# A change to a kernel

A Trainium2 kernel in raw Bass. Each change is traced through the code before it is run; then its result is given, and at the end why.

## The inputs

From the reference program:

~~~python
kernel_name = 'mk_flamingo_gated_d1_seqx_r4_3bbf6c'
~~~

The reference program's inputs, by name, type and shape:

~~~text
x: float32 [16, 256, 256]
ctx_1024: float32 [16, 256, 256]
g_xattn: float32 [1]
g_ffn: float32 [1]
L0_xattn_Wq: float32 [256, 256]
L0_xattn_bq: float32 [256]
L0_xattn_Wk: float32 [256, 256]
L0_xattn_bk: float32 [256]
L0_xattn_Wv: float32 [256, 256]
L0_xattn_bv: float32 [256]
L0_xattn_Wo: float32 [256, 256]
L0_xattn_bo: float32 [256]
L0_ffn_w_router: float32 [256, 8]
L0_ffn_w1: float32 [8, 256, 512]
L0_ffn_w3: float32 [8, 256, 512]
L0_ffn_w2: float32 [8, 512, 256]
L0_ffn_ws1: float32 [256, 512]
L0_ffn_ws3: float32 [256, 512]
L0_ffn_ws2: float32 [512, 256]
~~~

## The kernel

This version passes the check below. Parts that the changes do not touch are left out, as marked.

~~~python
from contextlib import ExitStack
import numpy as np
import concourse.bass as bass
from concourse import mybir
F32 = mybir.dt.float32
F32R = mybir.dt.float32r
I32 = mybir.dt.int32
U32 = mybir.dt.uint32
ALU = mybir.AluOpType
ACT = mybir.ActivationFunctionType
AX = mybir.AxisListType.X
P = 128
NB, L, E = 16, 256, 256
H, D = 16, 16
NX, HID = 8, 512
TC = L // P
EC = E // P
FC = HID // P
NTOK = NB * L
R = 3
RV = 4
RX = 7
RC = 2
AHEAD = 4
W_ORDER = (1, 0, 2, 3)
PAIRS = H // 2
HALF = PAIRS // 2
LATE = 2
ROWS = 64
GAP = ROWS // D
MROW = ROWS - 1
WP = 3
X2_PARTS = 4
PVW = 32
TR = 256
TS = TR // P
REG = NTOK + 2 * TR
NT = (2 * NTOK) // TR + 2 * NX
NR = NT + 1
assert NT - (2 * NTOK) // TR == NB
MIX_FROM = 2
EARLY = 6
WALL = (NX,) + tuple(range(NX))
SHARED = 2
SPLIT_AT = NB - 3
LAST_X = NB - AHEAD
BIAS_AT = {LAST_X: (LAST_X - 1, LAST_X), LAST_X + 1: (NB - 3, NB - 2, NB - 1)}
WSZ = 2 * EC * HID + FC * E
W3O, W2O = EC * HID, 2 * EC * HID
NST = NTOK // P
NS = NTOK // TR
XW = E + 1
QD = 32
FQ = E // (P // QD)
C_ID, C_UP, C_ONE, C_MROW = 0, P, 2 * P, 3 * P
C_EB = C_MROW + 1
C_TRI = C_EB + NX
C_THR = C_TRI + NX * NX
NTHR = NTOK // TR + 1
C_TI = C_THR + NTHR
C_MH = C_TI + NR
C_PAD = C_MH + 1
C_T2 = C_PAD + 1
C_T3 = C_T2 + NST
CW = C_T3 + NST
T_ROW, T_B, T_E, T_Z = 0, NR, NR + NX, NR + 2 * NX
T_N, T_L3, T_L1, T_L2 = T_Z + NX, T_Z + NX + 1, T_Z + NX + 2, T_Z + NX + 3
TW = T_L2 + 1
# ... lines 69 to 83 left out
def moved(e, sem, value):
    if isinstance(value, int) and value <= 0:
        return
    e.wait_ge(sem, value)
class Batch:
    def __init__(self, b):
        self.b = b
        self.slot = b % R
        self.turn = b // R
        self.v_slot = b % RV
        self.x_slot = b % RX
        self.c_slot = b % RC
    def n(self, per=1, k=0):
        return self.b * per + k
def build(nc, x, ctxT, gates, wT, bqk, bv, bo, wr, wall, cst, out):
    with ExitStack() as keep:
        def sem(name):
            return keep.enter_context(nc.semaphore(name))
        def sb(stack, name, shape, dt=F32):
            return stack.enter_context(nc.sbuf_tensor(name, shape, dt))
        qk_d = nc.dram_tensor("qk_d", (R, 8, P, L), F32, kind="Internal").ap()
        xs_d = nc.dram_tensor("xs_d", (NX * REG, XW), F32, kind="Internal").ap()
        yd = nc.dram_tensor("y_d", (2 * NTOK + P, E), F32, kind="Internal").ap()
        xT_d = nc.dram_tensor("xT_d", (NB, P, EC * L), F32, kind="Internal").ap()
        x2_d = nc.dram_tensor("x2_d", (NB, P, TC * E), F32, kind="Internal").ap()
        K = sb(keep, "consts", [P, CW])
# ... lines 110 to 113 left out
        acc = sb(keep, "mask_total", [P, TC, NX], F32R)
        counters = sb(keep, "counters", [P, 2, P], F32R)
        wraw = sb(keep, "w_raw", [P, WSZ])
        w_h0 = sb(keep, "w_h0", [P, WSZ], F32R)
# ... lines 118 to 124 left out
            wt_h = sb(a, "wt_h", [P, 3, EC, E], F32R)
# ... lines 126 to 211 left out
        SS = keep.enter_context(nc.psum_tensor("bank_ss", [P, 1024], F32))
        SM = keep.enter_context(nc.psum_tensor("bank_sm", [P, 1024], F32))
        bank = [SS[:, 0:512], SS[:, 512:1024], SM[:, 0:512], SM[:, 512:1024]]
        bank += [keep.enter_context(nc.psum_tensor(f"bank{i}", [P, 512], F32)) for i in range(4, 8)]
        T2, T0, T1 = bank[5], bank[6], bank[7]
        OT = [bank[4][:, 0:L], bank[4][:, L:2 * L]]
        V_RAMP, Q_RAMP = bank[4], T1
        mT_p, lg_p, rk_p = T0[0:H, 0:L], T1[:, 0:TC * NX], T2[:, 0:TC * NX]
        rk_tail = bank[4][:, 0:TC * NX]
        lg_tail = T2[:, TC * NX:2 * TC * NX]
        first_mT = (mT[0:2 * HALF, :], oT_h[0:2 * HALF, 0, :])
        psX, psY, psH1, psH3 = bank[4], bank[5], bank[2:4], bank[0:2]
# ... lines 224 to 238 left out
        x2_ok = sem("x2_ok"); xn2_ok = sem("xn2_ok"); x2_st = sem("x2_st"); xT_st = sem("xT_st")
        xn2T_ps = sem("xn2T_ps"); xn2T_ok = sem("xn2T_ok"); lg_ps = sem("lg_ps"); lgc_ok = sem("lgc_ok"); pos_ok = sem("pos_ok"); lgd_ok = sem("lgd_ok")
        ex_ok = sem("ex_ok"); oh_ok = sem("oh_ok"); rk_ps = sem("rk_ps"); slot_ok = sem("slot_ok")
        sc_done = [sem(f"sc_done{k}") for k in range(2)]; acc_ok = sem("acc_ok")
# ... lines 243 to 252 left out
        def iterations(e, one):
            for i in range(-AHEAD, NB):
                one(i)
        def by_scalar(batch):
            return batch.b < NB - 3
        def among_first(batch, n):
            return batch.b < n
        def exp_bank(b, pv):
            return SM if b == NB - 1 and pv % 2 or b == NB - 2 and pv == PAIRS - 1 else SS
        def q_bank(A):
            return Q_RAMP if among_first(A, R) else T2
        def max_bank(b, p):
            return SS if b == 0 and p % 2 else SM
        def late_pair(C, S, p):
            return (S, PAIRS - LATE + p) if p < LATE else (C, p - LATE)
        def parts(rows_d, first, n):
            return rows_d[bass.ds(first, n), :].rearrange("(t p) d -> p t d", p=P)
        def clear_behind(e, lists, done):
            for k in lists:
                z = e.value_load(tab[0:1, T_Z + k:T_Z + k + 1], min_val=0, max_val=NX * REG - 2 * TR)
                e.dma_start(xs_d[bass.ds(z, 2 * TR), :].rearrange("(t p) d -> p t d", p=P),
                            zero[:, :].unsqueeze(1).to_broadcast([P, 2 * TS, XW])).then_inc(done, 16)
        def mixed_at(j):
            first = max(0, 2 * (j - EARLY - MIX_FROM))
            return range(first, min(NB - 1, first + 2) if EARLY + MIX_FROM <= j < NB else first) if j < NB else range(NB - 1, NB)
        def part(i):
            return slice(i * WSZ // WP, (i + 1) * WSZ // WP)
        def stage(i, ahead):
            return Batch(i + ahead) if 0 <= i + ahead < NB else None
        @block.sync
        def _(sp):
            def load_x(n):
                moved(sp, var1_ok, n.n(1, -1))
                sp.dma_start(x_s[n.x_slot][:, :, :], x[bass.ds(n.b, 1)].rearrange("b (t p) d -> p (b t) d", p=P)).then_inc(x_in[n.b % 2], 16)
            def load_c(n):
                moved(sp, ch_ok, n.n())
                moved(sp, cl_ok, n.n())
                sp.dma_start(c_s[:, :, :], ctxT[bass.ds(n.b, 1)].rearrange("b (c p) t -> p (b c) t", p=P)).then_inc(c_in, 16)
# ... lines 291 to 293 left out
            def load_weights(w):
                sp.dma_start(wt_raw[:, w, :], wT[w].rearrange("p c n -> p (c n)")).then_inc(wt_in[w], 16)
# ... lines 296 to 307 left out
            sp.dma_start(wr_s[:, :, :], wr).then_inc(few_in, 16)
            def half_out(A, side):
                for high, done, st in ((0, (qH_ok, kH_ok)[side], high_st[side]), (2, (ql_ok, kl_ok)[side], low_st[side])):
                    moved(sp, st, A.n(16))
                    sp.wait_ge(done, A.n(1, 1))
                    c8 = 4 * side + high
                    sp.dma_start(qk_d[A.slot, c8:c8 + 2].rearrange("c p t -> p c t"), qk_s[:, c8:c8 + 2, :].bitcast(F32)).then_inc(st, 16)
            def terms_in(F, side):
                if among_first(F, R):
                    sp.wait_ge((q_zero, k_init)[side][F.b], 1)
                for st, terms, c8 in ((high_st[side], ((1, 2), (0, 1))[side], 4 * side), (low_st[side], ((0,), (2,))[side], 4 * side + 2)):
                    sp.wait_ge(st, F.n(16, 16))
                    rows = qk_d[F.slot, c8:c8 + 2].rearrange("c p t -> (c p) t").rearrange("(s j) t -> j s t", j=2 * D)
                    for term in terms:
                        dst = (q4, k4)[side][F.slot][term:P:GAP, :, :]
                        sp.dma_start(dst.bitcast(F32), rows).then_inc(stk[F.slot], 16)
            def max_rows(C):
                sp.wait_ge(mT_ok, C.n(1, 2))
                for par in range(2):
                    row = ROWS * par + MROW
                    sp.dma_start(q4[C.slot][row:row + 1, :, :].bitcast(F32), mT[par:H:2, :].bitcast(F32)).then_inc(mrow, 16)
            def first_rows(half):
                sp.wait_ge(mT_ok, half + 1)
                for par in range(2):
                    row = ROWS * par + MROW
                    sp.dma_start(q4[0][row:row + 1, HALF * half:HALF * half + HALF, :].bitcast(F32),
                                 first_mT[half][par:2 * HALF:2, :].bitcast(F32)).then_inc((first_mrow, mrow)[half], 16)
            def one(i):
# ... lines 336 to 338 left out
                if Eb and Eb.b > R:
                    load_c(Eb)
                if S3:
                    store_turned(S3)
                if F and not among_first(F, R):
                    sp.wait_ge(ss_ps, F.n(PAIRS, -(R - 1) * PAIRS))
                    terms_in(F, 1)
                    terms_in(F, 0)
                if A:
                    half_out(A, 1)
                if S2:
                    store_x2(S2)
                if X:
                    load_x(X)
                if A:
                    half_out(A, 0)
                if i == NB - 2:
                    load_shared(0)
                    load_shared(1)
            def load_tile(r):
                for fg in range(P // QD):
                    sp.dma_start(xq[QD * fg:QD * (fg + 1), :, :],
                                 xs_d[bass.ds(r, TR), FQ * fg:FQ * (fg + 1)].rearrange("(t p) d -> p t d", p=QD)).then_inc(xg_in, 16)
            def load_shared(j, done=None):
                moved(sp, xl_ok, j - 1 if done is None else done)
                sp.wait_ge(xT_st, min(NB, j + 1) * 16)
                sp.dma_start(xsT[j % 2][:, :, :].rearrange("p c t -> p (c t)"), xT_d[j]).then_inc(xs_in[j % 2], 16)
            def store_turned(b):
                sp.wait_ge(xn2T_ok, b.n(1, 1))
                sp.dma_start(xT_d[b.b], xn2T[:, :, :].rearrange("p c t -> p (c t)")).then_inc(xT_st, 16)
            def store_x2(b):
                sp.wait_ge(x2_ok, b.n(1, 1))
                moved(sp, x2_st, b.n(16))
                sp.dma_start(x2_d[b.b], x2_s[:, :, :].rearrange("p t d -> p (t d)")).then_inc(x2_st, 16)
            b0, b1, b2 = (Batch(k) for k in range(R))
            load_c(b1)
            load_x(b2)
            half_out(b0, 1)
            terms_in(b0, 1)
            load_c(b2)
            half_out(b0, 0)
            load_x(Batch(3))
            terms_in(b0, 0)
            half_out(b1, 1)
            load_c(Batch(3))
            terms_in(b1, 1)
            half_out(b1, 0)
            load_x(Batch(4))
            terms_in(b1, 0)
            first_rows(0)
            half_out(b2, 1)
            half_out(b2, 0)
            first_rows(1)
            terms_in(b2, 1)
            terms_in(b2, 0)
            for i in range(NB):
                one(i)
            store_turned(Batch(NB - 3))
            load_shared(2)
            store_x2(Batch(NB - 2))
            store_turned(Batch(NB - 2))
            load_shared(3)
            store_x2(Batch(NB - 1))
            load_shared(4)
            store_turned(Batch(NB - 1))
            load_shared(5)
            sp.wait_ge(ends_ok, 1)
            clear_behind(sp, (0,), z_first)
            sp.wait_ge(sc_done[0], NB * 32)
            sp.wait_ge(sc_done[1], NB * 32)
            sp.wait_ge(z_first, 16)
            load_tile(0)
            clear_behind(sp, (1, 2), z_done)
            sp.wait_ge(xt_ok, EARLY + 1)
            load_tile(TR)
            sp.wait_ge(tab_ok, 1)
            total = sp.value_load(tab[0:1, T_N:T_N + 1], min_val=2 * NX, max_val=NT)
            sp.wait_ge(z_done, 16 * 2)
            def tile_row(u):
                return sp.value_load(tab[0:1, bass.ds(u, 1)], min_val=0, max_val=NX * REG - TR)
            def load_routed(u):
                r = tile_row(u)
                sp.wait_ge(xt_ok, u + EARLY)
                load_tile(r)
            def load_rows(u):
                r = tile_row(u)
                moved(sp, y_st, u * 32)
                sp.dma_start(to[:, :].unsqueeze(2), parts(xs_d, r, TR)[:, :, E:XW].bitcast(I32), allow_slow_non_contiguous=True).then_inc(to_in, 16)
            load_routed(2)
            load_shared(EARLY)
# ... lines 429 to 446 left out
            def store_out(b):
                sp.wait_ge(mix_ok, b + 1)
                sp.dma_start(parts(out, b * TR, TR), o_o[b % 2][:, :, :]).then_inc(o_st[b % 2], 16)
# ... lines 450 to 462 left out
        @block.tensor
        def _(pe):
            def three(out, lhs, rhs, n, first=True, last=True):
                r = None
                for k in range(n):
                    (ah, al), (bh, bl) = lhs(k), rhs(k)
                    pe.matmul(out, ah, bh, start=first and k == 0, stop=False)
                    pe.matmul(out, al, bh, start=False, stop=False)
                    r = pe.matmul(out, ah, bl, start=False, stop=last and k == n - 1)
                return r
            def weights(batch, w):
                if among_first(batch, 1):
                    pe.wait_ge(wtl_ok, W_ORDER.index(w) + 1)
            def half_up(p, ps, off, done):
                for f in range(FC):
                    def weights(k):
                        at = slice(off + k * HID + f * P, off + k * HID + (f + 1) * P)
                        return w_h[p][:, at], w_l[p][:, at]
                    r = three(ps[f // 2][:, f % 2 * TR:(f % 2 + 1) * TR], weights,
                              lambda k: (xg_h[:, k, :], xg_l[:, k, :]), EC)
                r.then_inc(done, 1)
            def up1(g, p):
                pe.wait_ge(xl_ok, g + 1)
                moved(pe, sg_ok, g)
                half_up(p, psH1, 0, h1_ps)
            def up3(g, p):
                moved(pe, g_ok, g)
                half_up(p, psH3, W3O, h3_ps)
            def down(g, p):
                pe.wait_ge(gl_ok, g + 1)
                pe.wait_ge(y_ok, g + 1)
                for t in range(TS):
                    r = three(psY[:, t * E:(t + 1) * E], lambda k: (gT_h[:, k, t * P:(t + 1) * P], gT_l[:, k, t * P:(t + 1) * P]),
                              lambda k: (w_h[p][:, W2O + k * E:W2O + (k + 1) * E],
                                         w_l[p][:, W2O + k * E:W2O + (k + 1) * E]), FC)
                r.then_inc(w2_ps, 1)
            def keep_warm(at, n):
                for k in range(n):
                    pe.matmul(at, wt_h[:, 1, 0, 0:P], wt_h[:, 1, :, :].rearrange("p c n -> p (c n)"), start=True, stop=True)
            def scores_to_exp(V, pv):
                if pv == 0 and V.b == 0:
                    pe.wait_ge(first_mrow, 32)
                if pv == (0 if V.b else HALF):
                    pe.wait_ge(mrow, V.n(32, 32))
                moved(pe, exp_ok, V.n(PAIRS, pv - (V.b * PAIRS + pv > (NB - 1) * PAIRS - 2)))
                for par in range(2):
                    for half in range(TC):
                        own = slice(ROWS * par, ROWS * par + ROWS)
                        r = pe.matmul(exp_bank(V.b, pv)[:, par * 512 + half * L:par * 512 + (half + 1) * L],
                                      k4[V.slot][own, pv, half * P:(half + 1) * P], q4[V.slot][own, pv, :],
                                      start=True, stop=True)
                r.then_inc(ss_ps, 1)
            def scores_to_max(B, p):
                if p == 0:
                    pe.wait_ge(stk[B.slot], B.turn * 96 + 96)
                moved(pe, mx_ok, B.n(PAIRS, p - (among_first(B, 1) or B.b == 1 and p == 0)))
                if among_first(B, 1) and p == 1:
                    pe.wait_ge(gbo_ok, 1)
                for par in range(2):
                    for half in range(TC):
                        own = slice(ROWS * par, ROWS * par + MROW)
                        r = pe.matmul(max_bank(B.b, p)[:, par * 512 + half * L:par * 512 + (half + 1) * L],
                                      q4[B.slot][own, p, half * P:(half + 1) * P], k4[B.slot][own, p, :],
                                      start=True, stop=True)
                r.then_inc(sm_ps, 1)
            def values(V, g):
                if g == 0:
                    if among_first(V, RV):
                        pe.wait_ge(v_init, V.b + 1)
                    pe.wait_ge(vr_ok, max(R, V.n(1, 1)))
                pe.wait_ge(exp_ok, V.n(PAIRS, 2 * g + 2))
                moved(pe, ot_ok, V.n(4, g))
                for kc in range(TC):
                    for i in range(4):
                        h = 4 * g + i
                        r = pe.matmul(OT[g % 2][PVW * i:PVW * (i + 1), :], v_s[V.v_slot][:, kc, h, :],
                                      pT[:, h % 8, kc * L:(kc + 1) * L], start=kc == 0, stop=kc == TC - 1)
                r.then_inc(pv_ps, 1)
            def transposes(bnk, src, done):
                for ic in range(EC):
                    for t in range(TC):
                        r = pe.transpose(bnk[:, ic * L + t * P:ic * L + (t + 1) * P],
                                         src[:, t, ic * P:(ic + 1) * P], ident)
                r.then_inc(done, 1)
            def attention_rows(S):
                pe.wait_ge(ot_ok, S.n(4, 4))
                for qc in range(TC):
                    for g in range(4):
                        r = pe.transpose((T0, T1)[qc][:, g * P:(g + 1) * P], oT_s[S.b % 2][:, g, qc * P:(qc + 1) * P], ident)
                    r.then_inc(oq_ps, 1)
            def project(bnk, w, oc, src_h, src_l, done):
                three(bnk[:, oc * L:(oc + 1) * L],
                      lambda k: (wt_h[:, w, k, oc * P:(oc + 1) * P], wt_l[:, w, k, oc * P:(oc + 1) * P]),
                      lambda k: (src_h[:, k, :], src_l[:, k, :]), EC).then_inc(done, 1)
            def project_rows(bnk, t, src_h, src_l, high, rest, done):
                three(bnk[:, t * E:(t + 1) * E],
                      lambda k: (src_h[:, k, t * P:(t + 1) * P], src_l[:, k, t * P:(t + 1) * P]),
                      lambda k: (high[:, k, :], rest[:, k, :]), EC).then_inc(done, 1)
            def turn_max(C, S2):
                pe.wait_ge(mx_ok, C.n(PAIRS, PAIRS))
                if S2:
                    pe.wait_ge(oTl_ok, S2.n(1, 1))
                else:
                    moved(pe, xnTl_ok, min(NB, C.n(1, 3)))
                for qc in range(TC):
                    r = pe.transpose(mT_p[:, qc * P:(qc + 1) * P], mx[C.slot][:, qc, :], ident)
                r.then_inc(mT_ps, 1)
            def turn_first(half):
                pe.wait_ge(mx_ok, HALF * half + HALF)
                moved(pe, mT_ok, half)
                for qc in range(TC):
                    r = pe.transpose(T0[0:2 * HALF, qc * P:(qc + 1) * P], mx[0][:, qc, 2 * HALF * half:2 * HALF * (half + 1)], ident)
                r.then_inc(mT_ps, 1)
            def turn_out(S):
                pe.wait_ge(o_ok, S.n(1, 1))
                transposes(T0, o_s, oT_ps)
            def project_out(S2):
                weights(S2, 3)
                pe.wait_ge(oTl_ok, S2.n(1, 1))
                for t in range(TC):
                    project_rows(T1, t, oT_h, oT_l, wo_h, wo_l, op_ps)
            def turn_norm(S2):
                pe.wait_ge(xn2_ok, S2.n(1, 1))
                pe.wait_ge(x2_ok, S2.n(1, 1))
                transposes(T1, xn2_s[S2.slot][:, :, 0:E], xn2T_ps)
            def logits(S3, at):
                if among_first(S3, 1):
                    pe.wait_ge(few_in, 64)
                pe.wait_ge(xn2T_ok, S3.n(1, 1))
                for t in range(TC):
                    for k in range(EC):
                        r = pe.matmul(at[:, t * NX:(t + 1) * NX], xn2T[:, k, t * P:(t + 1) * P],
                                      wr_s[:, k, :], start=k == 0, stop=k == EC - 1)
                r.then_inc(lg_ps, 1)
            def rank(S3, at):
                pe.wait_ge(oh_ok, S3.n(1, 1))
                moved(pe, acc_ok, S3.n())
                if among_first(S3, 1):
                    pe.wait_ge(count_ok, 1)
                upper, ones = counters[:, 0, :], counters[:, 1, :]
                pe.matmul(at, ones, acc[:, :, :].rearrange("p t e -> p (t e)"), start=True, stop=False)
                r = pe.matmul(at, upper, msk[:, :, :].rearrange("p t e -> p (t e)"), start=False, stop=True)
                r.then_inc(rk_ps, 1)
            def one(i):
                A, B, C, S, S2, S3 = (stage(i, k) for k in (3, 1, 0, -1, -2, -3))
                for p in range(PAIRS):
                    V, pv = late_pair(C, S, p)
                    if V:
                        scores_to_exp(V, pv)
                    if B and among_first(B, 1) and p == 0:
                        keep_warm(SS[:, 0:512], 4)
                    if B and among_first(B, 1) and p == HALF + 1:
                        pe.wait_ge(xnTl_ok, A.n(1, 1))
                        turn_first(0)
                    if B:
                        scores_to_max(B, p)
                    if p == 0 and C and among_first(C, 1):
                        turn_first(1)
                    if p == 0 and C and not among_first(C, 1):
                        turn_max(C, S2)
                    if p == 0 and S3 and by_scalar(S3):
                        turn_norm(S3)
                    if p == 0 and S:
                        values(S, 2)
                    if p == 1 and S3:
                        logits(S3, lg_p)
                    if p == 1 and A:
                        pe.wait_ge(cl_ok, A.n(1, 1))
                        if among_first(A, R):
                            moved(pe, kh_ok, A.n())
                        else:
                            pe.wait_ge(vr_ok, A.n())
                        weights(A, 1)
                        for oc in range(EC):
                            project(T2, 1, oc, c_h[A.c_slot], c_l[A.c_slot], k_ps)
                    if p == 2 and S:
                        values(S, 3)
                    if p == 2 and A:
                        pe.wait_ge(xn_ok, A.n(1, 1))
                        if C:
                            pe.wait_ge(mT_ok, C.n(1, 2))
                        if S2:
                            pe.wait_ge(oTl_ok, S2.n(1, 1))
                        else:
                            moved(pe, xnTl_ok, A.n())
                        if A.b == 0:
                            pe.wait_ge(k_in, 16)
                        transposes(T0, xn_s, xnT_ps)
                    if p == 3 and A and among_first(A, R):
                        weights(A, 2)
                        moved(pe, vr_ok, A.n())
                        for t in range(TC):
                            project_rows(V_RAMP, t, c_h[A.c_slot], c_l[A.c_slot], wt_h[:, 2], wt_l[:, 2], v_ps)
                    if p == 3 and S2:
                        if S3:
                            pe.wait_ge(lgc_ok, S3.n(1, 1))
                        project_out(S2)
                    if p == 3 and S3:
                        if A:
                            pe.wait_ge(kh_ok, A.n(1, 1))
                        else:
                            pe.wait_ge(vr_ok, NB)
                        rank(S3, rk_p)
                    if p == 4 and C:
                        values(C, 0)
                    if p == 5 and S:
                        if A:
                            pe.wait_ge(xnTl_ok, A.n(1, 1))
                        elif S2:
                            pe.wait_ge(oTl_ok, S2.n(1, 1))
                        if S2:
                            pe.wait_ge(x2_ok, S2.n(1, 1))
                        if among_first(S, 1):
                            pe.wait_ge(gbo_ok, 1)
                        if C:
                            pe.wait_ge(mT_ok, C.n(1, 2))
                        attention_rows(S)
                    if p == 5 and A:
# ... lines 681 to 685 left out
                        if S3:
                            pe.wait_ge(pos_ok, S3.n(1, 1))
                        weights(A, 0)
                        for oc in range(EC):
# ... lines 690 to 694 left out
                    if p == 7 and A and not among_first(A, R):
                        pe.wait_ge(qh_ok, A.n(1, 1))
                        for t in range(TC):
                            project_rows(T2, t, c_h[A.c_slot], c_l[A.c_slot], wt_h[:, 2], wt_l[:, 2], v_ps)
                    if p == 7 and A and A.b == 0:
                        pe.wait_ge(few_in, 64)
                        pe.wait_ge(wt_in[3], 16)
                        for k in range(EC):
                            r = pe.matmul(SS[:, 512:512 + E], bv_s[:, k, :], wt_raw[:, 3, k * E:(k + 1) * E], start=k == 0, stop=k == EC - 1)
                        r.then_inc(bo_ps, 1)
                    if p == 7 and S2:
# ... lines 706 to 732 left out
            pe.wait_ge(vr_ok, NB)
            pe.wait_ge(pos_ok, NB - 3)
            pe.wait_ge(lgc_ok, x14.n(1, 1))
            down(0, SHARED)
# ... lines 737 to 742 left out
            for g in range(3, EARLY):
                up1(g, SHARED)
                if g == 3:
                    pe.wait_ge(acc_ok, NB)
                    pe.matmul(T0[:, 0:NX], counters[:, 1, :], acc[:, 0, :], start=True, stop=True).then_inc(cnt_ps, 1)
                up3(g, SHARED)
                down(g - 1, SHARED)
            def tile(g, p, before):
                up1(g, p)
                up3(g, p)
                down(g - 1, before)
            def value(column, k, least, most):
                return pe.value_load(tab[0:1, bass.ds(k + column, 1)], min_val=least, max_val=most)
            def expert(k, p, before, tb, ends):
                pe.wait_ge(w_ok, k * WP + 2 * WP)
                tile(tb, p, before)
                te = ends if isinstance(ends, list) else [value(T_E, k + i, EARLY + 2, EARLY + NT) for i in range(ends)]
                with pe.Fori(tb + 1, te[0]) as g:
                    tile(g, p, p)
                return te
# ... lines 763 to 795 left out
        def _(act):
            act.sem_inc(y_ok, 1)
            def high_weights(w):
                act.wait_ge(wt_in[w], 16)
                act.activation(wt_h[:, w, :, :] if w < 3 else wo_h[:, :, :], wt_raw[:, w, :].rearrange("p (c n) -> p c n", c=EC), ACT.Copy).then_inc(wth_ok, 1)
            def high_context(Eb):
                act.wait_ge(c_in, Eb.n(16, 16))
                moved(act, v_ps, Eb.n(2, -2 * (RC - 1)))
                act.activation(c_h[Eb.c_slot][:, :, :], c_s[:, :, :], ACT.Copy).then_inc(ch_ok, 1)
            def clear_k(i):
                act.activation(k4[i][:, :, :], K[:, C_MROW:C_MROW + 1].unsqueeze(2).to_broadcast([P, H // 2, L]), ACT.Copy).then_inc(k_init[i], 1)
            def clear_q(i):
                act.activation(q4[i][:, :, :], zero[:, 0:1].unsqueeze(2).to_broadcast([P, H // 2, L]), ACT.Copy).then_inc(q_zero[i], 1)
# ... lines 809 to 812 left out
            def probs(V, pv):
                if pv == 0 and among_first(V, 1):
                    act.wait_ge(wtl_ok, 4)
                    act.wait_ge(bo_ps, 1)
                act.wait_ge(ss_ps, V.n(PAIRS, pv + 1))
                moved(act, pv_ps, V.n(4, pv // 2 - 1))
                act.activation(pT[:, 2 * (pv % 4):2 * (pv % 4) + 2, :].rearrange("p h t -> p (h t)"),
                               exp_bank(V.b, pv)[:, :], ACT.Exp, scale=D ** -0.5).then_inc(exp_ok, 1)
            def head_out(V, g):
                if V:
                    act.wait_ge(pv_ps, V.n(4, g + 1))
                    moved(act, oq_ps, V.n(2, -2))
                    act.activation(oT_s[V.b % 2][:, g, :], OT[g % 2], ACT.Copy).then_inc(ot_ok, 1)
            def from_bank(dst, bnk, ps, b, used, count, done):
                act.wait_ge(ps, b.n(1, 1))
                moved(act, used, count)
                act.activation(dst[:, :, :], bnk[:, :].rearrange("p (c t) -> p c t", c=EC), ACT.Copy).then_inc(done, 1)
            def first_max(half):
                act.wait_ge(mT_ps, half + 1)
                act.activation(first_mT[half], T0[0:2 * HALF, 0:L], ACT.Copy, scale=-1.0).then_inc(mT_ok, 1)
            def out_high(S):
                from_bank(oT_h, T0, oT_ps, S, op_ps, S.n(2), oTh_ok)
            def norm(S2):
                act.wait_ge(shift2_ok, S2.n(1, 1))
                moved(act, sc_done[1], S2.n(32, 32 - R * 32))
                for t in range(TC):
                    r = act.activation(xn2_s[S2.slot][:, t, 0:E], x2_s[:, t, :], ACT.Identity, bias=shift2[:, t:t + 1], scale=rstd2[:, t:t + 1])
                r.then_inc(xn2_ok, 1)
            def norm_out(S3):
                moved(act, xT_st, S3.n(16))
                from_bank(xn2T, T1, xn2T_ps, S3, lg_ps, S3.n(), xn2T_ok)
            def router_exp(S3):
                act.wait_ge(lgd_ok, S3.n(1, 1))
                act.activation(ex[S3.slot][:, :, :], lgd[S3.slot][:, :, :], ACT.Exp).then_inc(ex_ok, 1)
            def one(i):
# ... lines 848 to 862 left out
                def before(p):
                    if p == 0 and F:
                        act.wait_ge(v_ps, F.n(2, 2))
                        moved(act, pv_ps, F.n(4, -4 * (RV - 1)))
                        act.activation(v_s[F.v_slot][:, :, :, 0:D], (V_RAMP if among_first(F, R) else T2)[:, :].rearrange("p (t h d) -> p t h d", t=TC, h=H),
                                       ACT.Copy).then_inc(vr_ok, 1)
                    if p == 0 and C and among_first(C, 1):
                        first_max(1)
                    if p == 0 and C and not among_first(C, 1):
                        act.wait_ge(mT_ps, C.n(1, 2))
                        act.wait_ge(first_mrow, 32)
                        moved(act, mrow, C.n(32))
                        act.activation(mT[:, :], mT_p, ACT.Copy, scale=-1.0).then_inc(mT_ok, 1)
                    if p == HALF + 1 and i == -1:
                        first_max(0)
                    if p == 1:
                        head_out(S, 2)
                    if p == 2 and A:
                        q_or_k(1, T2, k_ps, 0)
                    if p == 3:
                        head_out(S, 3)
                    if p == (2 if A and A.b == 0 else 3) and A:
                        from_bank(xnT_h, T0, xnT_ps, A, q_ps, A.n(2), xnTh_ok)
                    if p == 5:
                        head_out(C, 0)
                    if p == 6 and A:
                        q_or_k(0, q_bank(A), q_ps, 0)
                    if p == 7:
                        head_out(C, 1)
                    if p == 7 and S:
                        out_high(S)
                def behind(p):
                    if p == 0 and S3:
                        norm_out(S3)
                    if p == 2 and A:
                        q_or_k(1, T2, k_ps, 1)
                    if p == 4 and Eb:
                        if Eb.b > 0:
# ... lines 901 to 926 left out
                if A and among_first(A, 1):
                    act.wait_ge(few_in, 64)
                    act.activation(gate[:, :], gt[:, :], ACT.Tanh).then_inc(gate_ok, 1)
                    act.activation(counters[:, :, :].rearrange("p n q -> p (n q)"), K[:, C_UP:C_UP + 2 * P], ACT.Copy).then_inc(count_ok, 1)
            def x_high_shared(j, g):
                act.wait_ge(xs_in[j % 2], 16 * (j // 2) + 16)
                moved(act, h3_ps, g)
                act.activation(xg_h[:, :, :], xsT[j % 2][:, :, :], ACT.Copy).then_inc(xh_ok, 1)
            def x_high_routed(g):
                act.wait_ge(xt_ok, g + 1)
                act.wait_ge(h3_ps, g)
                act.activation(xg_h[:, :, :], psX[:, :].rearrange("p (c t) -> p c t", c=EC), ACT.Copy).then_inc(xh_ok, 1)
            def silu(g):
                act.wait_ge(h1_ps, g + 1)
                moved(act, g_ok, g)
                for n in range(2):
                    r = act.activation(sg[:, 2 * n:2 * n + 2, :].rearrange("p f t -> p (f t)"), psH1[n][:, :], ACT.Silu)
                r.then_inc(sg_ok, 1)
            def g_high(g):
                act.wait_ge(g_ok, g + 1)
                moved(act, w2_ps, g)
                act.activation(gT_h[:, :, :], gg[:, :, :], ACT.Copy).then_inc(gh_ok, 1)
            def y_early(g):
                act.wait_ge(w2_ps, g + 1)
                act.activation(ysh[:, g, :], psY[:, :], ACT.Copy).then_inc(y_ok, 1)
            def y_before(g, sent):
                act.wait_ge(w2_ps, g)
                moved(act, y_st, sent * 32)
                act.activation(y_s[:, :, :].rearrange("p t d -> p (t d)"), psY[:, :], ACT.Copy).then_inc(y_ok, 1)
# ... lines 956 to 1021 left out
        def _(v):
            seen = {"k": 0}
            def mark(ins):
                seen["k"] += 1
                ins.then_inc(chain, 1)
            def settle(apart=False):
                v.wait_ge(chain, seen["k"])
                if apart:
                    v.memset(spare_v[:, :], 0.0)
            def link(ins):
                mark(ins)
                settle()
# ... lines 1034 to 1036 left out
            def clear_q(i):
                v.tensor_copy(q4[i][:, :, :], zero[:, 0:1].unsqueeze(2).to_broadcast([P, H // 2, L])).then_inc(q_zero[i], 1)
            def clear_k(i):
                v.tensor_copy(k4[i][:, :, :], K[:, C_MROW:C_MROW + 1].unsqueeze(2).to_broadcast([P, H // 2, L])).then_inc(k_init[i], 1)
            def clear_v(i):
                v.memset(v_s[i][:, :, :, D:D + 1], 1.0)
                v.memset(v_s[i][:, :, :, D + 1:PVW], 0.0).then_inc(v_init, 1)
            def weights_low(first, count):
                for n, w in list(enumerate(W_ORDER))[first:first + count]:
                    v.wait_ge(wth_ok, n + 1)
                    rest, high = (wt_l[:, w], wt_h[:, w]) if w < 3 else (wo_l[:, :, :], wo_h[:, :, :])
                    v.tensor_tensor(rest, wt_raw[:, w, :].rearrange("p (c n) -> p c n", c=EC), high.bitcast(F32), ALU.subtract).then_inc(wtl_ok, 1)
            def scale_gates():
                v.wait_ge(gate_ok, 1)
                link(v.tensor_scalar(gsc[:, 0:1], gate[:, 1:2], 1.0 / 3.0, None, ALU.mult))
                link(v.tensor_scalar(gsc[:, 1:2], gate[:, 1:2], 2.0 / 3.0, None, ALU.mult))
            def out_bias():
                v.wait_ge(bo_ps, 1)
                v.wait_ge(few_in, 64)
                link(v.tensor_tensor(gbo[:, :], SS[:, 512:512 + E], gbo[:, :], ALU.add))
                v.tensor_scalar(gbo[:, :], gbo[:, :], gate[:, 0:1], None, ALU.mult).then_inc(gbo_ok, 1)
            def bank_chunks(bnk):
                return bnk[:, :].rearrange("p (c t) -> p c t", c=EC)
# ... lines 1060 to 1062 left out
            def low(dst, ps, high):
                return v.tensor_tensor(dst, ps, high.bitcast(F32), ALU.subtract)
            def stats(src, st):
                for t in range(TC):
                    r = v.bn_stats(st[:, t, :], src[:, t, :])
                mark(r)
            def mean_and_variance(st, mv):
                settle(apart=True)
                for t in range(TC):
                    r = v.bn_aggr(mv[:, t, :], st[:, t, :])
                mark(r)
            def add_eps(mv, done):
                settle()
                if mv is bmv2:
                    v.tensor_scalar(mean2[:, :], mv[:, :, 0], -1.0, None, ALU.mult)
                v.tensor_scalar(mv[:, :, 1], mv[:, :, 1], 1e-5, None, ALU.add).then_inc(done, 1)
            def row_max(B, p):
                v.wait_ge(sm_ps, B.n(PAIRS, p + 1))
                if p == 0:
                    moved(v, mT_ps, B.n(1, 2 - R))
                v.tensor_reduce(mx[B.slot][:, :, :].rearrange("p t (q r) -> p r t q", r=2)[:, :, :, p],
                                max_bank(B.b, p)[:, :].rearrange("p (r t k) -> p r t k", r=2, t=TC), AX, ALU.max).then_inc(mx_ok, 1)
            def best_two(S3, at):
                v.wait_ge(lg_ps, S3.n(1, 1))
                for t in range(TC):
                    r = v.max(m8[:, t, :], at[:, t * NX:(t + 1) * NX])
                link(r)
                for t in range(TC):
                    r = v.max_index(top[:, t, :], m8[:, t, :], at[:, t * NX:(t + 1) * NX])
                r.then_inc(lgc_ok, 1)
                moved(v, ex_ok, S3.n(1, 1 - R))
                v.tensor_tensor(lgd[S3.slot][:, :, :], m8[:, :, :], m8[:, :, 0:1].to_broadcast([P, TC, NX]), ALU.subtract).then_inc(lgd_ok, 1)
            def masks(S3):
                v.wait_ge(lgc_ok, S3.n(1, 1))
                link(v.tensor_tensor(oh[:, :, :, :],
                                     K[:, C_TI:C_TI + NX].unsqueeze(1).unsqueeze(1).to_broadcast([P, TC, 2, NX]),
                                     top[:, :, 0:2].unsqueeze(3).to_broadcast([P, TC, 2, NX]), ALU.is_equal))
                link(v.tensor_tensor(msk[:, :, :], oh[:, :, 0, :], oh[:, :, 1, :], ALU.add))
                v.tensor_tensor(acc[:, 1, :], acc[:, 0, :].bitcast(F32), msk[:, 0, :].bitcast(F32), ALU.add).then_inc(oh_ok, 1)
            def positions(S3, at):
                v.wait_ge(rk_ps, S3.n(1, 1))
                v.tensor_tensor(pos[:, :, :], at.rearrange("p (t e) -> p t e", t=TC),
                                K[:, C_EB:C_EB + NX].unsqueeze(1).to_broadcast([P, TC, NX]), ALU.add).then_inc(pos_ok, 1)
            def list_slots(S3):
                v.wait_ge(pos_ok, S3.n(1, 1))
                link(v.tensor_tensor(pr[:, :, :, :], oh[:, :, :, :], pos[:, :, :].unsqueeze(2).to_broadcast([P, TC, 2, NX]), ALU.mult))
                link(v.tensor_reduce(slot[:, :, :], pr[:, :, :, :], AX, ALU.add))
                moved(v, sc_done[1], S3.n(32, -32))
                v.tensor_copy(slot_i[S3.b % 2][:, :, :], slot[:, :, :]).then_inc(slot_ok, 1)
                v.tensor_tensor(acc[:, 0, :], acc[:, 1, :].bitcast(F32), msk[:, 1, :].bitcast(F32), ALU.add).then_inc(acc_ok, 1)
            def score_sum(S3):
                v.wait_ge(ex_ok, S3.n(1, 1))
                link(v.tensor_reduce(ssum[:, :], ex[S3.slot][:, :, :], AX, ALU.add))
                mark(v.reciprocal(rec[:, :], ssum[:, :]))
            def score_weights(S3):
                settle()
                v.scalar_tensor_tensor(wts[:, S3.n(TC):S3.n(TC, TC), :], ex[S3.slot][:, :, 0:2], gsc[:, 1:2],
                                       rec[:, :].unsqueeze(2).to_broadcast([P, TC, 2]), ALU.mult, ALU.mult)
            def residual(S2):
                v.wait_ge(op_ps, S2.n(2, 2))
                v.wait_ge(xb_ok, S2.n(1, 1))
                moved(v, x2_st, S2.n(16))
                v.scalar_tensor_tensor(x2_s[:, :, :], T1[:, :].rearrange("p (t d) -> p t d", t=TC), gate[:, 0:1],
                                       x_s[S2.x_slot][:, :, :], ALU.mult, ALU.add).then_inc(x2_ok, 1)
            def residual_stats(S2):
                v.wait_ge(x2_ok, S2.n(1, 1))
                stats(x2_s, bst2)
            def residual_variance(S2):
                mean_and_variance(bst2, bmv2)
                add_eps(bmv2, var2_ok)
            def norm(S2):
                v.wait_ge(rstd2_ok, S2.n(1, 1))
                moved(v, sc_done[1], S2.n(32, 32 - R * 32))
                for t in range(TC):
                    r = v.tensor_scalar(xn2_s[S2.slot][:, t, 0:E], x2_s[:, t, :], bmv2[:, t, 0:1], rstd2[:, t:t + 1], ALU.subtract, ALU.mult)
                r.then_inc(xn2_ok, 1)
            def divide(S):
                v.wait_ge(oq_ps, S.n(2, 2))
                moved(v, oT_ps, S.n())
                for qc, bnk in enumerate((T0, T1)):
                    r = v.reciprocal(rsum[:, qc, :], bnk[:, :].rearrange("p (h w) -> p h w", w=PVW)[:, :, D])
                link(r)
                for qc, bnk in enumerate((T0, T1)):
                    r = v.tensor_tensor(o_s[:, qc, :].rearrange("p (h d) -> p h d", d=D),
                                        bnk[:, :].rearrange("p (h w) -> p h w", w=PVW)[:, :, 0:D],
                                        rsum[:, qc, :].unsqueeze(2).to_broadcast([P, H, D]), ALU.mult)
                r.then_inc(o_ok, 1)
            def out_low(S):
                v.wait_ge(oTh_ok, S.n(1, 1))
                low(oT_l[:, :, :], bank_chunks(T0), oT_h[:, :, :]).then_inc(oTl_ok, 1)
            def one(i):
                Eb, A, B, S, S2, S3, S4 = (stage(i, k) for k in (4, 3, 1, -1, -2, -3, -4))
                def stats_ahead():
                    v.wait_ge(x_in[Eb.b % 2], 16 * (Eb.b // 2) + 16)
                    stats(x_s[Eb.x_slot], bst)
                def variance_ahead():
                    moved(v, xn_ok, Eb.n())
                    mean_and_variance(bst, bmv)
                    add_eps(bmv, var1_ok)
                def before(p):
                    if p == 0 and Eb and Eb.b == R:
                        stats_ahead()
                        variance_ahead()
                    if p == 2 and S3:
                        best_two(S3, lg_p)
                    if p == 4 and S2:
                        residual(S2)
                    if p == 5 and S2:
                        residual_variance(S2)
                    if p == 6 and S:
                        divide(S)
                    if p == 7 and S2 and not by_scalar(S2):
                        norm(S2)
                def behind(p):
                    if p == 0 and Eb and Eb.b != R:
                        stats_ahead()
                    if p == 0 and S4:
                        score_sum(S4)
                        score_weights(S4)
                    if p == 1 and S4:
                        list_slots(S4)
                    if p == 1 and Eb and Eb.b != R:
                        variance_ahead()
                    if p == 2 and S3:
                        masks(S3)
                    if p == 3 and A:
                        v.wait_ge(xnTh_ok, A.n(1, 1))
                        low(xnT_l[:, :, :], bank_chunks(T0), xnT_h[:, :, :]).then_inc(xnTl_ok, 1)
                    if p == 4 and S2:
                        residual_stats(S2)
                    if p == 4 and S3:
                        positions(S3, rk_p)
                    if p == 5 and i == NB - 1:
                        list_slots(S3)
                        score_sum(S3)
                        score_weights(S3)
                    if p == 7 and S:
                        out_low(S)
                    if i == NB - 1 and p in (0, 1, 3):
                        n = (0, 1, None, 2)[p]
                        v.wait_ge(w_used, n + 1)
                        v.tensor_tensor(w_l0[:, part(n)], wraw[:, part(n)], w_h0[:, part(n)].bitcast(F32), ALU.subtract).then_inc(w_ok, 1)
                    if i == NB - 1 and p == 2:
                        x_low_shared(0, 0)
                for p in range(PAIRS):
                    before(p)
                    if B:
                        row_max(B, p)
                    behind(p)
                if Eb and Eb.b == 0:
                    weights_low(0, 3)
                    v.wait_ge(k_in, 16)
                    clear_k(0)
                if A and A.b == 0:
                    weights_low(3, 1)
                if A and among_first(A, R - 1):
                    clear_v(A.b + 1)
                if A and A.b == 0:
                    scale_gates()
                    mark(v.tensor_copy(zero[:, E:E + 1].bitcast(I32), K[:, C_PAD:C_PAD + 1]))
                if A and A.b == 1:
                    out_bias()
                if A and A.b == R:
                    clear_v(R)
            def x_low_shared(j, g):
                v.wait_ge(xh_ok, g + 1)
                low(xg_l[:, :, :], xsT[j % 2][:, :, :], xg_h[:, :, :]).then_inc(xl_ok, 1)
            def turn_rows(g):
                v.wait_ge(xg_in, g * 64 + 64)
                v.wait_ge(xl_ok, g)
                v.transpose(psX[:, :].rearrange("p (c t q) -> p c t q", c=EC, q=QD),
                            xq[:, :, :].rearrange("p t (c j) -> p c t j", c=EC)).then_inc(xt_ok, 1)
            def x_low_routed(g):
                v.wait_ge(xh_ok, g + 1)
                low(xg_l[:, :, :], psX[:, :].rearrange("p (c t) -> p c t", c=EC), xg_h[:, :, :]).then_inc(xl_ok, 1)
            def gated(g):
                v.wait_ge(sg_ok, g + 1)
                v.wait_ge(h3_ps, g + 1)
                moved(v, gl_ok, g)
                for n in range(2):
                    r = v.tensor_tensor(gg[:, 2 * n:2 * n + 2, :].rearrange("p f t -> p (f t)"),
                                        sg[:, 2 * n:2 * n + 2, :].rearrange("p f t -> p (f t)"), psH3[n][:, :], ALU.mult)
                r.then_inc(g_ok, 1)
            def g_low(g):
                v.wait_ge(gh_ok, g + 1)
                low(gT_l[:, :, :], gg[:, :, :], gT_h[:, :, :]).then_inc(gl_ok, 1)
# ... lines 1249 to 1315 left out
            g_low(4)
            v.wait_ge(pos_ok, NB)
            turn_rows(EARLY)
            gated(5)
# ... lines 1320 to 1336 left out
            def add_early(j):
                r = v.scalar_tensor_tensor(x2a[:, j, :], ysh[:, j, :], gsc[:, 0:1], x2a[:, j, :], ALU.mult, ALU.add)
                mark(r)
            def add_late(j):
                v.wait_ge(w2_ps, end + (j + 1 - EARLY))
                v.scalar_tensor_tensor(x2a[:, j, :], psY[:, :], gsc[:, 0:1], x2a[:, j, :], ALU.mult, ALU.add).then_inc(y_ok, 1)
# ... lines 1343 to 1355 left out
            def add_pair(b, k):
                v.wait_ge(yg_in[b], 16)
                settle()
                for t in range(TS):
                    at = x2a[:, b, t * E:(t + 1) * E]
                    r = v.scalar_tensor_tensor(at, yg[:, b, t, k, :], wts[:, TS * b + t, k:k + 1], at, ALU.mult, ALU.add)
                mark(r)
            PAIR_AT = {NB - 5: (NB - 1, 0), NB - 4: (NB - 1, 1), NB - 3: (NB - 2, 0), NB - 2: (NB - 2, 1)}
# ... lines 1364 to 1407 left out
            def load_w(k, i):
                moved(po, w_ok, (k - 1) * WP + i + 1)
                po.dma_start(wraw[:, part(i)], wall[WALL[k]][:, part(i)]).then_inc(w_in[i], 16)
# ... lines 1411 to 1423 left out
            def carry(n):
                po.wait_ge(spare_ok, n + 1)
                po.tensor_tensor(spare_p[:, 1:2], spare_p[:, 0:1], spare_p[:, 0:1], ALU.add).then_inc(spare_ok, 1)
# ... lines 1427 to 1429 left out
            def root(mv, rs, asked, b, done):
                po.wait_ge(asked, b.n(1, 1))
                po.tensor_tensor(rs[:, :], mv[:, :, 1], power[:, :].to_broadcast([P, TC]), ALU.pow).then_inc(done, 1)
            def add_bias(S2):
                if among_first(S2, 1):
                    po.wait_ge(gbo_ok, 1)
                xr = x_s[S2.x_slot]
                po.tensor_tensor(xr[:, :, :], xr[:, :, :], gbo[:, :].unsqueeze(1).to_broadcast([P, TC, E]), ALU.add).then_inc(xb_ok, 1)
# ... lines 1438 to 1453 left out
                def leave_low(side, high_ok, done):
                    po.wait_ge(high_ok, A.n(1, 1))
                    high, rest = (qk_s[:, 4 * side + 2 * half:4 * side + 2 * half + 2, :] for half in range(2))
                    po.tensor_tensor(rest, rest.bitcast(F32), high.bitcast(F32), ALU.subtract).then_inc(done, 1)
# ... lines 1458 to 1466 left out
                def context_low():
                    po.wait_ge(ch_ok, Eb.n(1, 1))
                    po.tensor_tensor(c_l[Eb.c_slot][:, :, :], c_s[:, :, :], c_h[Eb.c_slot][:, :, :].bitcast(F32), ALU.subtract).then_inc(cl_ok, 1)
                def norm_terms():
                    root(bmv2, rstd2, var2_ok, S2, rstd2_ok)
                    if by_scalar(S2):
                        po.wait_ge(rstd2_ok, S2.n(1, 1))
                        po.tensor_tensor(shift2[:, :], mean2[:, :], rstd2[:, :], ALU.mult).then_inc(shift2_ok, 1)
# ... lines 1475 to 1524 left out
            def scatter_y(g):
                po.wait_ge(to_in, g * 16 + 16)
                po.wait_ge(y_ok, g + 2)
                po.wait_ge(go_ok, g)
                po.tensor_tensor(go[:, 1:2], go[:, 0:1], go[:, 0:1], ALU.add).then_inc(go_ok, 1)
                for t in range(TS):
                    po.indirect_dma_start(
                        out=yd, out_offset=bass.IndirectOffsetOnAxis(ap=to[:, t:t + 1].bitcast(U32), axis=0),
                        in_=y_s[:, t, :], in_offset=None).then_inc(y_st, 16)
# ... lines 1534 to 1556 left out
def kernel(**inputs):
# ... lines 1558 to 1562 left out
    P_ = 128
    def chunks(w):
        return w.reshape(-1, P_, w.shape[-1]).transpose(1, 0, 2)
    def rows(v):
        return _np.broadcast_to(v[None, :], (P_, v.shape[0]))
    wT = _np.stack([chunks(a["L0_xattn_" + n].T) for n in ("Wq", "Wk", "Wv", "Wo")])
    def quads(w):
        return w.reshape(4, 2, 32, w.shape[-1]).transpose(0, 2, 1, 3).reshape(P_, 2, w.shape[-1])
# ... lines 1571 to 1587 left out
    args = [nc.dram_tensor(k, v.shape, _mybir.dt.from_np(v.dtype), kind="ExternalInput").ap() for k, v in arrays.items()]
    o = nc.dram_tensor("out", (NTOK, E), _mybir.dt.float32, kind="ExternalOutput").ap()
# ... lines 1590 to 1593 left out
~~~

## The check

Each version is built for the chip and then run in the instruction-level simulator with its race detector on. The run must end, and the outputs must be finite and agree with the reference within bounds. A version can fail by a data race, a semaphore race, a deadlock, NaN or inf, wrong values, a read of memory that it has not written, or a refusal by the build. The simulator fills memory that was never written with NaN and refuses most reads of bytes that still belong to an earlier tile.

## Change 1, to the kernel above

~~~diff
--- before.py
+++ after.py
@@ -375,18 +375,18 @@
             load_x(b2)
             half_out(b0, 1)
             terms_in(b0, 1)
+            half_out(b0, 0)
             load_c(b2)
-            half_out(b0, 0)
+            terms_in(b0, 0)
             load_x(Batch(3))
-            terms_in(b0, 0)
             half_out(b1, 1)
+            half_out(b1, 0)
+            terms_in(b1, 1)
             load_c(Batch(3))
-            terms_in(b1, 1)
-            half_out(b1, 0)
+            terms_in(b1, 0)
+            half_out(b2, 1)
+            first_rows(0)
             load_x(Batch(4))
-            terms_in(b1, 0)
-            first_rows(0)
-            half_out(b2, 1)
             half_out(b2, 0)
             first_rows(1)
             terms_in(b2, 1)
@@ -607,10 +607,15 @@
                 A, B, C, S, S2, S3 = (stage(i, k) for k in (3, 1, 0, -1, -2, -3))
                 for p in range(PAIRS):
                     V, pv = late_pair(C, S, p)
+                    if i == NB - 1 and p == 0:
+                        pe.wait_ge(pos_ok, NB - AHEAD)
+                        keep_warm(T2[:, :], 4)
                     if V:
                         scores_to_exp(V, pv)
+                    if i == NB - 1 and p == 0:
+                        keep_warm(T2[:, :], 4)
                     if B and among_first(B, 1) and p == 0:
-                        keep_warm(SS[:, 0:512], 4)
+                        keep_warm(SS[:, 0:512], 7)
                     if B and among_first(B, 1) and p == HALF + 1:
                         pe.wait_ge(xnTl_ok, A.n(1, 1))
                         turn_first(0)
@@ -637,6 +642,8 @@
                             project(T2, 1, oc, c_h[A.c_slot], c_l[A.c_slot], k_ps)
                     if p == 2 and S:
                         values(S, 3)
+                    if p == 2 and A and A.b == 1:
+                        keep_warm(SS[:, 0:512], 7)
                     if p == 2 and A:
                         pe.wait_ge(xn_ok, A.n(1, 1))
                         if C:
@@ -1160,9 +1167,6 @@
                     mean_and_variance(bst, bmv)
                     add_eps(bmv, var1_ok)
                 def before(p):
-                    if p == 0 and Eb and Eb.b == R:
-                        stats_ahead()
-                        variance_ahead()
                     if p == 2 and S3:
                         best_two(S3, lg_p)
                     if p == 4 and S2:
@@ -1182,6 +1186,10 @@
                     if p == 1 and S4:
                         list_slots(S4)
                     if p == 1 and Eb and Eb.b != R:
+                        variance_ahead()
+                    if p == 1 and Eb and Eb.b == R:
+                        stats_ahead()
+                    if p == 2 and Eb and Eb.b == R:
                         variance_ahead()
                     if p == 2 and S3:
                         masks(S3)
~~~

### Trace

1. The hunks, in order.
 - SP ramp: `half_out`, `load_c`, `terms_in`, `load_x` and `first_rows` change places (high_st, low_st, stk, c_in, x_in, first_mrow).
 - PE, i=15, p=0: a wait on `pos_ok` for 12 and two `keep_warm(T2[:, :], 4)`.
 - PE, i=-1: 7 warm matmuls into SS[:, 0:512] instead of 4.
 - PE, i=-2, p=2: 7 new warm matmuls into SS[:, 0:512].
 - DVE: statistics of batch 3 move from before row_max(0,0) to behind(1), and the variance to behind(2).

2. Can `half_out(b0, 0)` ahead of `load_c(b2)` starve its producers? It waits for q of batch 0, projected at i=-3. That iteration has Eb=1, so `high_context` waits c_in 32, supplied by contexts 0 and 1. Context 2 is first needed at i=-2. No cycle.

3. `half_out(b1, 0)` now precedes `load_c(Batch(3))`. Batch 1's q comes at i=-2, where Eb=2 needs x2 and c2, both issued earlier. `load_c(3)` waits ch_ok and cl_ok for 3, both from i=-2. It also stands behind `terms_in(b1, 1)`, which waits `k_init[1]`; the scalar call that clears k4[1] is left out, so its place is not shown.

4. `load_x(Batch(3))` stands behind `terms_in(b0, 0)`, which needs batch 0's q terms and q_zero[0]. DVE reads x3 only at i=-1, behind(1). PE's scores for batch 0 need the same terms (`stk` at 96), so nothing there waits for x3 first.

5. `half_out(b2, 1)` and `first_rows(0)` precede `load_x(Batch(4))`. Batch 2's k is projected at i=-1, p=1, and mT_ok 1 follows p=5. DVE asks for x4 at i=0. For x_in[0], the load waits var1_ok 3, so the wait for 32 (batch 2) was passed before batch 4 can increment.

6. Shared DMA counts: `half_out(b2, 1)` raises high_st[1] and low_st[1] to 48 only after SP passed the waits for 32 in `terms_in(b1, 1)`. For side 0, `half_out(b2, 0)` comes after `terms_in(b1, 0)`. Every term copy waits the full multiple of 16, which is the completion rule of the Trainium skill's DMA page.

7. DVE at i=-1: row_max(0,0), row_max(0,1), then stats; row_max(0,2), then variance. Could row_max(0,2) need batch 3? PE reaches it through the k projection of A=2, with cl_ok 3 and kh_ok 2, and needs mx_ok 1. None is batch 3's. Between `mark` in `stats` and `settle(apart=True)` the chain count is kept by `seen`, so bn_aggr still waits for bn_stats.

8. Warm matmuls at i=-2: SS[:, 0:512] is one bank. `out_bias` reads SS[:, 512:512 + E], the next bank, so the PSUM page's collision rule is not met. No scores exist yet, as B is None at i=-2. wt_h[:, 1] was waited for by `weights(A, 1)` at i=-3. The later scores to SS start fresh on the same in-order PE.

9. T2 at i=15: what was read last there? rank(11) writes T2[:, 0:16] at i=14, and `positions` reads it, giving pos_ok 12 = NB - AHEAD. The last v in T2 (batch 15) was covered when PE waited vr_ok 16 at i=13, p=3. rank(12) starts at p=3 with start=True, after the warm matmuls, and `positions` waits rk_ps 13. No group is open when the bits are cleared.

10. Can the new wait hang? positions(11) is at DVE i=14, behind(4). Before it, DVE needs op_ps 26 and rk_ps 12, from PE i=14, p=3, already issued. Nothing there needs PE at i=15.

11. Does wt_h still own its bytes at i=15? It lives in stack `a`, and its last projection is at i=12. At i=14 and 15 xsT and the first parts of w_l0 are written, with no visible wait on the new matmuls. If either reuses wt_h's space, that is a race. The allocations are left out, so no overlap is shown; this remains the open risk.

12. Forecast: the printed lines yield no fault. The riskiest new access is the T2 warm write, closed by `pe.wait_ge(pos_ok, NB - AHEAD)`; its wt_h read is the residual doubt, which would appear as a data race.

Verdict before the run: it passes the check (chance of passing: 62 in 100).

### Result

The version failed with a data race.

~~~text
RaceCondition: Single-core race (core 0)
READ(wt_h) without proper synchronization with prior op WRITE(xsT_1) that updates xs_in1 to 16, but this READ only waited on xs_in1 >= 0. The prior op is SDMA packets on HWDGE queue of SP (qSPDynamicHW) engines 0,1,2,3,4,5,6,7,8,9,10,11,12,13,14,15 (#260 on engine 0).
Prior Instruction I-621 :  SP DMACopy wait:S[xT_st]>=32 out=[dt.float32@xsT_1_set:[[512, 128], [1, 512]]] in=[dt.float32@xT_d_set+65536:[[512, 128], [1, 512]]] queue=qSPDynamicHW mode=Copy oob_is_err=True cce_op=AluOpType.bypass single_packet=False ant_dge_precooked=True  update:S[xs_in1]+=16
Current Instruction I-4954 :  PE Matmult wait:S[pos_ok]>=12 out=[dt.float32@bank5_set:[[512, 128], [1, 512]]] in=[dt.float32r@wt_h_set+512:[[1536, 128], [1, 512]], dt.float32r@wt_h_set+512:[[1536, 128], [1, 128]]] start_tensor_calc=True stop_tensor_calc=True tile_size=(128, 128) tile_position=(0, 0) 
~~~

## Trying a fix

Step 11 found this: at i=15 `keep_warm` (I-4954, wait `pos_ok` 12) reads `wt_h` while `load_shared(1)` (I-621, wait `xT_st` 32) writes `xsT_1`; its `xs_in1` 16 is unawaited. Both late calls need a live operand: `k4` of batch 15.

~~~diff
--- before.py
+++ after.py
@@ -497,7 +497,7 @@
                                          w_l[p][:, W2O + k * E:W2O + (k + 1) * E]), FC)
                 r.then_inc(w2_ps, 1)
-            def keep_warm(at, n):
+            def keep_warm(at, n, src=wt_h[:, 1, :, :]):
                 for k in range(n):
-                    pe.matmul(at, wt_h[:, 1, 0, 0:P], wt_h[:, 1, :, :].rearrange("p c n -> p (c n)"), start=True, stop=True)
+                    pe.matmul(at, src[:, 0, 0:P], src.rearrange("p c n -> p (c n)"), start=True, stop=True)
             def scores_to_exp(V, pv):
                 if pv == 0 and V.b == 0:
@@ -610,9 +610,9 @@
                     if i == NB - 1 and p == 0:
                         pe.wait_ge(pos_ok, NB - AHEAD)
-                        keep_warm(T2[:, :], 4)
+                        keep_warm(T2[:, :], 4, k4[C.slot][:, 0:2, :])
                     if V:
                         scores_to_exp(V, pv)
                     if i == NB - 1 and p == 0:
-                        keep_warm(T2[:, :], 4)
+                        keep_warm(T2[:, :], 4, k4[C.slot][:, 0:2, :])
                     if B and among_first(B, 1) and p == 0:
                         keep_warm(SS[:, 0:512], 7)
~~~

PE waited for `stk[0]` at 576 in `scores_to_max` of batch 15 at i=14, so `k4[0]` has landed, with its constant rows. Pairs 0 and 1 are read again by `scores_to_exp` at i=15, p=2 and 3, so their bytes must still be live. The 512 columns fill T2 as before. No count changes. The remaining risk is the T2 write against a reader in left-out lines, or a later fault that the first one hid. Chance of passing: 87 in 100.

The patched version passed the check.

The pass confirms that moving both late calls to `k4` of batch 15 clears the race and that no later fault was hidden behind it; the patched version was not run on a chip. The patch cures the fault, adds no wait and keeps every warm matmul and the early `load_shared` calls. "need a live operand" is too strong: making SP hold `load_shared(1)` back until both calls finish would also order the pair, at the cost of that overlap.

## Why change 1 failed

The rule is the one the race detector applies: a read of bytes by one engine and a DMA's write to them issued from another engine need a semaphore order, one way or the other. Before the change, SP's `store_turned(S3)` at i = NB - 2 waited `xn2T_ok` for batch 11, which follows `turn_norm` on PE and so every projection that reads `wt_h`. The lines that set `S3` on SP are left out; batch 11 is read off the stages that PE uses and the `store_turned` calls after the loop. The added reads come after that point, and no printed wait of SP before `load_shared(1)` covers them. The allocations are left out too; that `wt_h` and `xsT_1` share bytes is known from the message.

On a chip the matmul results in T2 are never read, since every later read of T2 is of columns that a later matmul has overwritten, and a PE read changes nothing in `xsT_1`. No output would be harmed by this pair, by the code; whether arbitrary operand bytes do anything else on the chip was not run.

The trace in hindsight. Step 11 asked the right question, "Does wt_h still own its bytes at i=15?", named the inner stack and the late loads, and then left it at "no overlap is shown". The printed code gave strong evidence: `wt_h` is made with `sb(a, ...)` while `acc`, `counters` and `w_h0` use `keep`, and a separate stack lets its bytes be reused.

Step 12 then named the T2 write, which is sound, as the riskiest access and left the read as residual doubt. Step 9 guards the output bank only; it is right on T2's printed readers and on 12 = NB - AHEAD. Step 6's counts hold: 16 per DMA, so 32 for batch 1 and 48 for batch 2.

The patched version keeps the T2 wait and changes only what is read, so the write that step 12 feared was not the fault. The forecast of a pass should have been a failure by a data race.

To carry over. When a filler matmul is added late in a kernel, check the lifetime of the operands it reads as carefully as the bank it writes: a tensor on an inner allocation stack, past its last real use, may already be the target of a later phase's DMA.
